# A change to a kernel

A Trainium2 kernel in raw Bass. Each change is traced through the code before it is run; then its result is given, and at the end why.

## The inputs

From the reference program:

~~~python
kernel_name = 'mk_perceiver_d2_seqx_r2_0c2e60'
~~~

The reference program's inputs, by name, type and shape:

~~~text
x: float32 [4, 128, 512]
ctx_1024: float32 [4, 2048, 512]
L0_xattn_Wq: float32 [512, 512]
L0_xattn_bq: float32 [512]
L0_xattn_Wk: float32 [512, 512]
L0_xattn_bk: float32 [512]
L0_xattn_Wv: float32 [512, 512]
L0_xattn_bv: float32 [512]
L0_xattn_Wo: float32 [512, 512]
L0_xattn_bo: float32 [512]
L0_attn_W_in: float32 [2320, 512]
L0_attn_conv_w: float32 [1280, 4]
L0_attn_conv_b: float32 [1280]
L0_attn_dt_bias: float32 [16]
L0_attn_A_log: float32 [16]
L0_attn_D_param: float32 [16]
L0_attn_norm_w: float32 [1024]
L0_attn_W_out: float32 [512, 1024]
L0_ffn_gate_w: float32 [8, 512]
L0_ffn_gate_b: float32 [8]
L0_ffn_expert_bias: float32 [8]
L0_ffn_w1: float32 [8, 512, 2048]
L0_ffn_b1: float32 [8, 2048]
L0_ffn_w2: float32 [8, 2048, 512]
L0_ffn_b2: float32 [8, 512]
L1_xattn_w_q: float32 [512, 512]
L1_xattn_b_q: float32 [512]
L1_xattn_w_kv: float32 [512, 1024]
L1_xattn_b_kv: float32 [1024]
L1_xattn_w_out: float32 [512, 512]
L1_xattn_b_out: float32 [512]
L1_attn_Wq: float32 [512, 512]
L1_attn_bq: float32 [512]
L1_attn_Wk: float32 [512, 512]
L1_attn_bk: float32 [512]
L1_attn_Wv: float32 [512, 512]
L1_attn_bv: float32 [512]
L1_attn_Wo: float32 [512, 512]
L1_attn_bo: float32 [512]
L1_ffn_gate_w: float32 [8, 512]
L1_ffn_w_gate: float32 [8, 256, 512]
L1_ffn_w_up: float32 [8, 256, 512]
L1_ffn_w_down: float32 [8, 512, 256]
~~~

## The kernel

This version passes the check below. Parts that the changes do not touch are left out, as marked.

~~~python
from contextlib import ExitStack
import math
import concourse.bass as bass
from concourse import mybir
F32 = mybir.dt.float32
ALU = mybir.AluOpType
ACT = mybir.ActivationFunctionType
AX = mybir.AxisListType
P = 128
B = 4
T = B * P
D = 512
KD = D // P
Z = 2048
ZB = 512
NZB = Z // ZB
# ... lines 17 to 25 left out
E = 8
# ... lines 27 to 29 left out
MORE = (T - 1) // P
TILES = E + MORE
# ... lines 32 to 53 left out
        self.ready, self.read = sems[0], dict(zip(("act", "dve", "exp"), sems[1:]))
        self.number, self.reader, self.count, self.at, self.before = {}, {}, {}, {}, {}
# ... lines 56 to 77 left out
def build(nc, a, out):
    ctx = ExitStack()
    with ctx:
# ... lines 81 to 102 left out
        csum_blk = sb("csum_blk", [P, B * NZB, KD])
# ... lines 104 to 117 left out
        ctx_raw = overlay("ctx_raw", 36 * KB, [P, NZB, KD, ZB])
        ctx_hi = overlay("ctx_hi", 4 * KB, [P, NZB, KD, ZB], F32R)
        ctx_lo = overlay("ctx_lo", 36 * KB, [P, NZB, KD, ZB], F32R)
# ... lines 121 to 187 left out
        tokens_at = [nc.dram_tensor(f"tokens_at{n}", ((TILES + 1) * P, D), F32, kind="Internal").ap() for n in range(2)]
# ... lines 189 to 221 left out
        ctx_loaded = [sem(f"ctx_loaded{j}") for j in range(NZB)]
# ... lines 223 to 230 left out
        k_moved = [sem(f"k_moved{j}") for j in range(NZB)]
# ... lines 232 to 357 left out
        PROLOGUE = NZB + ZC // 2
# ... lines 359 to 363 left out
        def kv_bank(tile):
            return tile % 8 if isinstance(tile, int) and tile < PROLOGUE else 7
        block = ctx.enter_context(nc.Block())
        @block.sync
        def _(sp):
            def wait_in_loop(semaphore, value):
                sp.wait_ge(semaphore, value)
                sp.sem_inc(sp_waited, 1)
            for b in range(B):
                sp.dma_start(X[:, b], a["x"][b]).then_inc(x_loaded[b], 16)
            sp.dma_start(wq0[:], a["wq0"]).then_inc(w0_loaded, 16)
            sp.dma_start(cols[:], a["cols"]).then_inc(consts_loaded, 16)
            sp.dma_start(bv0[:], a["bv0"]).then_inc(consts_loaded, 16)
            sp.dma_start(w_raw[:], a["w_kv0"]).then_inc(w_loaded, 16)
            for j in range(NZB):
                sp.dma_start(ctx_raw[:, j], a["ctxT"][0, j]).then_inc(ctx_loaded[j], 16)
            def move_k(k, g, j):
                wait_in_loop(k_read, k + 1)
                for r in range(4):
                    sp.dma_start(K_rows[g % 2][j * DK:(j + 1) * DK, r], K_tile[j % 2][r * DK:(r + 1) * DK])\
                      .then_inc(k_moved[j], 16)
            for j in range(NZB):
                move_k(j, 0, j)
            for i in range(2):
                move_k(NZB + i, 1, i)
            sp.wait_ge(zeros_made, 1)
# ... lines 390 to 396 stand in the diff
                        j = i - 8
                        wait_in_loop(kv_tile, b * 2 * H + (PROLOGUE + tiles_before(i) + 1))
                        sp.dma_start(ctx_raw[:, j], a["ctxT"][bass.ds(b + 1, 1), j].rearrange("o p k z -> (o p) k z"))\
                          .then_inc(ctx_loaded[j], 16)
            for i in range(2, H - G):
                move_k((B - 1) * H + NZB + i, i // 4 + 1, i % 4)
            sp.wait_ge(kv_tile, PROLOGUE + 2 * H * B - 12)
            for j in range(NZB):
                sp.wait_ge(k_moved[j], 64 * B * G)
            sp.dma_start(wo0, a["wo0"]).then_inc(wo0_loaded, 16)
            for dst, src in ((w_xbc, "w_xbc"), (w_zdt, "w_zdt"), (w_out, "w_out")):
                sp.dma_start(dst, a[src]).then_inc(wB_loaded, 16)
            sp.wait_ge(o_written, B * G + 2)
            sp.dma_start(rows[:], a["rows"]).then_inc(rows_loaded, 16)
            def quarter_loads(e, q):
                sp.dma_start(w1q[q], a["w1"][bass.ds(e, 1), q].rearrange("o p f -> (o p) f"))\
                  .then_inc(w1_loaded[q], 16)
                sp.dma_start(w2q[q], a["w2"][bass.ds(e, 1), q].rearrange("o p k f -> (o p) k f"))\
                  .then_inc(w2_loaded[q], 16)
            sp.wait_ge(gated_ready, B)
            for q in range(4):
                quarter_loads(0, q)
            sp.wait_ge(tiles2.read["dve"], tiles2.count[("mo", B - 1)])
            sp.dma_start(b2, a["b2"]).then_inc(b2_loaded, 16)
            for dst, src in ((ctx_head, "ctx_head"), (wqA, "wqA"), (wkA, "wkA"), (wvA, "wvA"), (woA, "woA")):
                sp.dma_start(dst, a[src]).then_inc(wD_loaded, 16)
            def token_rows(l, t):
                wait_in_loop(gathered[l], t)
                src = tokens_at[l].rearrange("(t p) d -> t p d", p=P)
                src = src[t] if isinstance(t, int) else src[bass.ds(t, 1)].rearrange("o p d -> (o p) d")
                sp.dma_start(rows_in, src).then_inc(rows_in_loaded[l], 16)
            def tile_loads(t, e):
                token_rows(0, t)
                for q in range(4):
                    wait_in_loop(h_written, t * 4 + q + 1)
                    wait_in_loop(quarter_done, t * 4 + q + 1)
# ... lines 433 to 442 stand in the diff
            for dst, src in ((wqB, "wqB"), (wkB, "wkB"), (wvB, "wvB"), (woB, "woB")):
                sp.dma_start(dst, a[src]).then_inc(wE_loaded, 16)
            sp.wait_ge(tiles3.ready, tiles3.number[("o3", B - 1)] + 1)
            def small_loads(n, e):
                for dst, src in ((wg[n], "wg"), (wu[n], "wu"), (wd[n], "wd")):
                    sp.dma_start(dst, a[src][bass.ds(e, 1)].rearrange("o p k f -> (o p) k f"))\
                      .then_inc(wF_loaded[n], 16)
            for n in range(2):
                sp.wait_ge(down_done, n + 1)
                small_loads(n, n)
# ... lines 453 to 459 stand in the diff
                    small_loads(n, i * 2 + n)
            sp.wait_ge(experts_known[1], 1)
            for t in range(E, TILES):
                token_rows(1, t)
                sp.wait_ge(down_done, t + 1)
                small_loads(t % 2, sp.value_load(expert_int[0:1, t - E:t - E + 1], min_val=0, max_val=E - 1))
            token_rows(1, TILES)
            for b in range(B):
                sp.wait_ge(out_copied[b % 2], b // 2 + 1)
                sp.dma_start(out[b], X[:, b]).then_inc(stored, 16)
            sp.wait_ge(stored, B * 16)
        @block.gpsimd
        def _(pool):
            def scatter_tokens(l):
                pool.wait_ge(zeros_stored, 2 * (TILES + 1) * 16)
                pool.wait_ge(slot_known[l], 1)
                for b in range(B):
                    pool.indirect_dma_start(tokens_at[l], bass.IndirectOffsetOnAxis(ap=slot_int[:, b:b + 1], axis=0),
                                            xn[:, b], None).then_inc(scattered[l], 16)
            def near_diagonal(m, start, keep, fill, pattern, channel, made, count):
                pool.memset(m, start).then_inc(made, 1)
                pool.wait_ge(made, count)
# ... lines 482 to 495 left out
            def queries(n, batch, g, splits):
                if not (isinstance(n, int) and n < 2):
                    pool.wait_ge(scores_ready, n * 8 - 8)
                pool.wait_ge(ctx_split, splits)
                for r in range(4):
                    d = slice(r * DK, (r + 1) * DK)
                    own = xn[d, batch, g * P:(g + 1) * P] if isinstance(batch, int) else \
                        xn[d, bass.ds(batch, 1), g * P:(g + 1) * P].rearrange("p o t -> p (o t)")
                    for j in range(NZB):
                        ins = pool.tensor_copy(q_rows[g % 2][j * DK:(j + 1) * DK, r], own)
                    ins.then_inc(q_copied, 1)
                    pool.wait_ge(q_copied, n * 4 + (r + 1))
                pool.sem_inc(q_ready, 1)
            def split_context(m, n):
                j, k = n // 2, slice(n % 2 * 2, n % 2 * 2 + 2)
                pool.wait_ge(ctx_hi_made, m + 1)
                pool.wait_ge(ctx_summed, m + 1)
                pool.tensor_tensor(ctx_lo[:, j, k], ctx_raw[:, j, k], ctx_hi[:, j, k].bitcast(F32), ALU.subtract)\
                    .then_inc(ctx_split, 1)
            for n in range(2 * NZB):
                split_context(n, n)
            for m in range(G):
                tiles1.wait_read(pool, ("q0", m))
            queries(0, 0, 0, 2 * NZB)
            queries(1, 0, 1, 2 * NZB)
# ... lines 521 to 527 stand in the diff
                    for n in range(half * NZB, (half + 1) * NZB):
                        split_context(b * 2 * NZB + (2 * NZB + n), n)
                    queries(b * G + (G + half), b + 1, half, b * 2 * NZB + (2 * NZB + (half + 1) * NZB))
            queries((B - 1) * G + 2, B - 1, 2, B * 2 * NZB)
            queries((B - 1) * G + 3, B - 1, 3, B * 2 * NZB)
            pool.wait_ge(o_written, B * G + 2)
            near_diagonal(upper[:], 1.0, ALU.is_ge, 0.0, [[1, P]], -1, masks_made, 1)
            near_diagonal(later[:], 1.0, ALU.is_gt, 0.0, [[-1, P]], 1, masks_made, 3)
            near_diagonal(causal[:], 0.0, ALU.is_gt, -MASK, [[0, 4], [-1, P]], 1, masks_made, 5)
            pool.memset(ones[:], 1.0).then_inc(masks_made, 1)
            pool.iota(count[:], [[1, P]], base=0, channel_multiplier=0, allow_small_or_imprecise_dtypes=True)\
                .then_inc(masks_made, 1)
            pool.iota(own[:], [[0, 8]], base=0, channel_multiplier=1, allow_small_or_imprecise_dtypes=True)\
                .then_inc(masks_made, 1)
            pool.wait_ge(tiles2.ready, tiles2.number[("o0", B - 1)] + 1)
            pool.memset(pre.rearrange("p m (b t) -> p m b t", b=B)[:, :, :, 0:TAPS - 1], 0.0)\
                .then_inc(pad_zero, 1)
            pool.wait_ge(rows_loaded, 16)
            for b in range(B):
                tiles2.wait_read(pool, ("xt", b, 1))
                pool.tensor_tensor(xD[:, b], xtok[:, b], row("d_param"), ALU.mult).then_inc(xD_ready, 1)
            tiles2.wait_ready(pool, ("gt", B - 1))
            pool.wait_ge(masks_made, 9)
# ... lines 551 to 563 left out
        def _(act):
# ... lines 565 to 572 left out
            def turn_read(tiles, st, dst):
                for b in range(B):
                    turn_read_one(tiles, st, dst, b)
            def turn_read_one(tiles, st, dst, b):
                tiles.wait_ready(act, (st, "turn", b))
                act.activation(dst[:, :, b * P:(b + 1) * P],
# ... lines 579 to 586 left out
            def k_tile(n, tile, g, j):
# ... lines 588 to 590 left out
                elif not (isinstance(n, int) and n == 0):
# ... lines 592 to 609 left out
            def context_rounded(batch, n):
                j, k = n // 2, slice(n % 2 * 2, n % 2 * 2 + 2)
                act.wait_ge(ctx_loaded[j], batch * 16 + 16)
                act.activation(ctx_hi[:, j, k], ctx_raw[:, j, k], ACT.Copy)\
                   .then_inc(ctx_hi_made, 1)
            def head(s, i, tile, b=None, before=True, partial=True, scores=True, project=True, more_context=True):
                if partial:
                    partial_output(s - 2)
                if before:
                    probs_read(s - 1, 0)
                if project:
                    k_tile(b * G + (i // 4 + 1), tile, (i // 4 + 1) % G, i % 4)
                if more_context and 10 <= i <= 13:
                    context_rounded(b + 1, 2 * (i - 10) + 1)
                if before:
                    probs_read(s - 1, 2)
                if scores:
                    exps(s, i)
                if more_context and 9 <= i <= 12:
                    context_rounded(b + 1, 2 * (i - 9))
            for n in range(2 * NZB):
                context_rounded(0, n)
            for j in range(NZB):
# ... lines 633 to 639 stand in the diff
                head((B - 1) * H + i, i, (B - 1) * 2 * H + PROLOGUE + tiles_before(i), B - 1, before=i <= H, scores=i < H,
                     project=i < H - G, more_context=False)
            turn_read(tiles2, "a0", xnT)
            std(1)
            turn_read(tiles2, "n1", xnT)
            act.wait_ge(pad_zero, 1)
            preb = pre.rearrange("p m (b t) -> p m b t", b=B)
            def conv_sigmoid(m):
                act.wait_ge(conv_acc, m + 1)
                if m >= 4:
                    act.wait_ge(conv_ready, m - 3)
                act.activation(sig[:, m % 4], conv[:, m], ACT.Sigmoid).then_inc(conv_sig, 1)
            for m in range(CB):
                tiles2.wait_ready(act, ("xbc", m))
                act.activation(preb[:, m, :, TAPS - 1:], ps[:, tiles2.bank(("xbc", m))].rearrange("p (b t) -> p b t", b=B),
                               ACT.Copy).then_inc(tiles2.read["act"], 1)
                if m >= 2:
                    conv_sigmoid(m - 2)
            conv_sigmoid(CB - 2)
            conv_sigmoid(CB - 1)
            act.wait_ge(dt_in, 1)
            act.activation(dts[:, 2], dts[:, 1], ACT.Exp, scale=-1.0).then_inc(dt_step_act, 1)
            act.wait_ge(dt_in, 2)
# ... lines 663 to 676 left out
            for n, (b, q) in enumerate(SEG):
                tiles2.wait_ready(act, ("seg", b, q))
                if n >= 4:
                    tiles2.wait_ready(act, ("y", b - 1, 1))
                act.activation(decay[:, n % 4], ps[:, tiles2.bank(("seg", b, q))], ACT.Exp)\
                   .then_inc(tiles2.read["act"], 1)
            for b in range(B):
                act.wait_ge(gated_ready, b + 1)
                step(act.activation(sqj, gated[:, b], ACT.Square, accum_out=small[:, 4, b:b + 1]))
            act.sem_inc(sq_ready, 1)
            act.wait_ge(dt_in, 3)
            act.activation(small[:, 6], small[:, 5], ACT.Sqrt).then_inc(sq_ready, 1)
            for b in range(B):
                for f in range(2):
                    tiles2.wait_ready(act, ("gturn", b, f))
                    act.activation(gT[:, 4 * f:4 * f + 4, b * P:(b + 1) * P],
                                   ps[:, tiles2.bank(("gturn", b, f))].rearrange("p (k t) -> p k t", k=4),
                                   ACT.Copy).then_inc(tiles2.read["act"], 1)
            std(2)
            turn_read(tiles2, "n2", xnT)
            tiles2.wait_ready(act, "oneT")
            act.activation(onehotT, ps[0:E, tiles2.bank("oneT")], ACT.Copy).then_inc(tiles2.read["act"], 1)
            def tile_tokens(l, t):
# ... lines 700 to 706 stand in the diff
                    for m in range(4):
                        ins = act.activation(hT[q % 2][:, m], ps[:, q % 2, m * P:(m + 1) * P], ACT.Relu,
                                             bias=w1q[q][:, KD * FQ + m:KD * FQ + m + 1])
                    ins.then_inc(h_written, 1)
                tile_tokens(0, t + 1)
            act.wait_ge(combined[0], TILES + 1)
            for b in range(B):
                act.activation(X[:, b], ps[:, 4 + b], ACT.Copy).then_inc(x_copied, 1)
            def small_attention(st, norm, kbias, wait_w):
                std(norm)
                turn_read(tiles3, "n" + st, xnT)
                for m in range(G):
                    tiles3.wait_ready(act, ("k" + st, m))
                    act.activation(kT[:, m], ps[:, tiles3.bank(("k" + st, m))], ACT.Identity,
                                   bias=col(kbias, m)).then_inc(tiles3.read["act"], 1)
                base = 0 if st == "3" else B * G
                def exps(b, r):
                    n = b * 4 + r
                    act.wait_ge(sm_max, base + n + 1)
                    if b >= 2:
                        tiles3.wait_ready(act, ("t" + st, b - 2, r))
                    for g in range(G):
# ... lines 729 to 758 left out
                        for r in following:
                            exps(b + 1, r)
                        turned_read(b, 0)
                        turned_read(b, 2)
                    else:
                        turned_read(b, 0)
                        for r in following[:1]:
                            exps(b + 1, r)
                        turned_read(b, 2)
                        for r in following[1:]:
                            exps(b + 1, r)
                values_read(B - 1)
            row0v = small[:, 4:8]
            small_attention("3", 3, "bk1", 9)
            small_attention("4", 4, "bk2", 9)
            std(5)
            turn_read(tiles3, "n5", xnT)
            act.wait_ge(choice_ready, 1)
            act.activation(topv[:, 1], topv[:, 0], ACT.Sigmoid).then_inc(choice_ready, 1)
            def gate(t):
                act.wait_ge(gu_tile, t * 2 + 1)
                act.wait_ge(hu_ready, t + 1)
                act.activation(sgF, ps[:, 0, 0:IB * P].rearrange("p (m s) -> p m s", m=IB), ACT.Sigmoid)\
# ... lines 782 to 788 stand in the diff
            act.wait_ge(combined[1], TILES + 1)
            for b in range(0, B, 2):
                act.activation(X[:, b], ps[:, 4 + b], ACT.Copy).then_inc(out_copied[0], 1)
        @block.vector
        def _(dve):
            steps = [0]
            def step(ins):
                steps[0] += 1
                ins.then_inc(dve_step, 1)
                dve.wait_ge(dve_step, steps[0])
            def last_step(ins):
                steps[0] += 1
                ins.then_inc(dve_step, 1)
            def rsqrt(v, r, t):
                step(dve.reciprocal(r, r))
                step(dve.tensor_tensor(t, v, r, ALU.mult))
                step(dve.tensor_tensor(t, t, r, ALU.mult))
                step(dve.tensor_scalar(t, t, -0.5, 1.5, ALU.mult, ALU.add))
                step(dve.tensor_tensor(r, r, t, ALU.mult))
            def layernorm(n, with_stats=True):
                if with_stats:
                    for b in range(B):
                        if n == 0:
# ... lines 812 to 822 left out
                for b in range(B):
                    dve.tensor_scalar(xn[:, b], X[:, b], mv[:, b, 0:1], small[:, 1, b:b + 1],
                                      ALU.subtract, ALU.mult).then_inc(xn_ready[n], 1)
            def add_output(tiles, st, bias=None):
                if bias is not None:
                    for b in range(B):
                        ins = dve.tensor_tensor(X[:, b], X[:, b], row(bias), ALU.add)
                    step(ins)
                for b in range(B):
                    tiles.wait_ready(dve, (st, b))
                    ins = dve.tensor_tensor(X[:, b], ps[:, tiles.bank((st, b))], X[:, b], ALU.add)
                    ins.then_inc(tiles.read["dve"], 1)
                    if b >= 1:
                        tiles.wait_read(dve, (st, b - 1))
                        dve.bn_stats(stats[:, b - 1], X[:, b - 1])
                tiles.wait_read(dve, (st, B - 1))
                step(dve.bn_stats(stats[:, B - 1], X[:, B - 1]))
            dve.wait_ge(consts_made, 8)
            layernorm(0)
            for n in range(2):
                dve.wait_ge(w_hi_made, n + 1)
                dve.tensor_tensor(w_lo[:, n], w_raw[:, n], w_hi[:, n].bitcast(F32), ALU.subtract).then_inc(w_split, 1)
            dve.wait_ge(consts_loaded, 32)
# ... lines 846 to 852 stand in the diff
                context_sum(0, n)
            for m in range(G):
                if m == G // 2:
                    for n in range(NZB, 2 * NZB):
                        context_sum(0, n)
                tiles1.wait_ready(dve, ("q0", m))
                dve.tensor_scalar(xn[:, :, m * P:(m + 1) * P],
                                  ps[:, tiles1.bank(("q0", m))].rearrange("p (b t) -> p b t", b=B), col("bq0", m), QSCALE,
                                  ALU.add, ALU.mult).then_inc(tiles1.read["dve"], 1)
            tiles1.wait_read(dve, ("q0", G - 1))
            def v_tile(tile, v, pair):
                dve.wait_ge(kv_tile, tile + 1)
                dve.tensor_tensor(V[pair][:, 2 * v:2 * v + 2], ps[:, kv_bank(tile)].rearrange("p (c d) -> p c d", c=2),
                                  bv0[:, pair * 2 * P:(pair + 1) * 2 * P].unsqueeze(1).to_broadcast([P, 2, 2 * P]),
                                  ALU.add).then_inc(v_read, 1)
            def maxima(s, i):
                for c in range(2):
                    dve.wait_ge(scores_ready, 2 * s + c + 1)
                    ins = dve.tensor_reduce(negmax[:, i % 2, 1 + c:2 + c], ps[:, 2 * c:2 * c + 2], AX.XY, ALU.max)
                ins.then_inc(max_part, 1)
                dve.wait_ge(max_part, s + 1)
                dve.tensor_scalar(negmax[:, i % 2, 0:1], negmax[:, i % 2, 1:2], negmax[:, i % 2, 2:3], -1.0,
                                  ALU.max, ALU.mult).then_inc(max_ready, 1)
# ... lines 876 to 886 left out
            def group_output(n, g, batch):
                dve.wait_ge(folded, n * 4 + 4)
                dst = xn[:, batch, g * P:(g + 1) * P] if isinstance(batch, int) else \
                    xn[:, bass.ds(batch, 1), g * P:(g + 1) * P].rearrange("p o t -> p (o t)")
                dve.tensor_tensor(dst.rearrange("p (h d) -> p h d", h=4),
                                  ps[:, 6, g % 2 * P:(g % 2 + 1) * P].rearrange("p (h d) -> p h d", h=4),
                                  osum[:, 2].unsqueeze(2).to_broadcast([P, 4, DK]), ALU.mult).then_inc(o_written, 1)
            def head(s, i, tile, b=None, before=True, partial=True, scores=True, project=True, values=True,
                     more_context=True):
                if scores:
                    maxima(s, i)
                if partial and i % 4 == 1:
                    group_output(b * G + (i // 4 - 1), i // 4 - 1, b)
                if before:
                    probs_read(s - 1, 1)
                if more_context and 10 <= i <= 13:
                    context_sum(b + 1, 2 * (i - 10) + 1)
                if before:
                    probs_read(s - 1, 3)
                if more_context and 9 <= i <= 12:
                    context_sum(b + 1, 2 * (i - 9))
                if before and i % 4 == 0:
                    row_factors(b * G + (i // 4 - 1), i // 4 - 1)
                if values:
                    for k, v in enumerate(value_tiles(i)[0]):
                        v_tile(tile + (1 + k if project else k), v, value_tiles(i)[1])
            for j in range(NZB):
                v_tile(3 * j + 1, 2 * j, 0)
# ... lines 915 to 921 stand in the diff
                head((B - 1) * H + i, i, (B - 1) * 2 * H + PROLOGUE + tiles_before(i), B - 1, before=i <= H,
                     scores=i < H, project=i < H - G, values=i < 8, more_context=False)
            dve.wait_ge(rows_loaded, 16)
            dve.wait_ge(masks_made, 9)
            add_output(tiles2, "o0", "bo0")
            layernorm(1, with_stats=False)
            preb = pre.rearrange("p m (b t) -> p m b t", b=B)
            def silu(m):
                dve.wait_ge(conv_sig, m + 1)
                dve.tensor_tensor(conv[:, m], conv[:, m], sig[:, m % 4], ALU.mult).then_inc(conv_ready, 1)
            for m in range(CB):
                cm = conv[:, m].rearrange("p (b t) -> p b t", b=B)
                tiles2.wait_read(dve, ("xbc", m))
                step(dve.tensor_scalar(cm, preb[:, m, :, 0:P], col("conv_w", m * TAPS), col("conv_b", m),
                                       ALU.mult, ALU.add))
                for k in range(1, TAPS):
                    ins = dve.scalar_tensor_tensor(cm, preb[:, m, :, k:k + P], col("conv_w", m * TAPS + k), cm,
                                                   ALU.mult, ALU.add)
                    if k < TAPS - 1:
                        step(ins)
                ins.then_inc(conv_acc, 1)
                if m >= 1:
                    silu(m - 1)
# ... lines 945 to 1098 left out
                ins.then_inc(pick_ready[l], 1)
            def put_tile(l):
                dve.tensor_scalar(put[:], slot_row, own[:, 0:1], None, ALU.is_equal).then_inc(put_ready[l], 1)
            def first_tile(tiles, l):
                pick_tile(l)
                tiles.wait_ready(dve, "slot_row")
                dve.tensor_copy(slot_row, ps[:, tiles.bank("slot_row")]).then_inc(tiles.read["dve"], 1)
                tiles.wait_read(dve, "slot_row")
                put_tile(l)
                for y in (y_hi, y_lo):
                    ins = dve.tensor_scalar(y[:], xn[:, 0], 0.0, None, ALU.mult)
                ins.then_inc(y_written[l], 1)
            def next_put(l, t):
                dve.wait_ge(combined[l], t + 1)
                dve.tensor_scalar(own[:, 0:1], own[:, 0:1], float(P), None, ALU.add).then_inc(tile_step[l], 1)
                dve.wait_ge(tile_step[l], t + 1)
                put_tile(l)
            def tile_output(l, t):
                dve.tensor_copy(y_hi[:], ps[:, 2]).then_inc(y_rounded[l], 1)
                dve.wait_ge(y_rounded[l], t + 1)
                dve.tensor_tensor(y_lo[:], ps[:, 2], y_hi[:].bitcast(F32), ALU.subtract).then_inc(y_written[l], 1)
            step(dve.tensor_scalar(own[:, 0:1], own[:, 0:1], -float(P), None, ALU.add))
            first_tile(tiles2, 0)
# ... lines 1122 to 1128 stand in the diff
            def small_attention(st, norm, qbias, vbias, obias):
                layernorm(norm, with_stats=(st == "3"))
                for m in range(G):
                    tiles3.wait_ready(dve, ("q" + st, m))
                    dve.tensor_scalar(qT[:, m], ps[:, tiles3.bank(("q" + st, m))], col(qbias, m),
                                      1.0 if st == "3" else QSCALE, ALU.add, ALU.mult)\
                       .then_inc(tiles3.read["dve"], 1)
                S4 = lambda v: v.rearrange("p (h z) -> p h z", h=4)
                for b in range(B):
                    ins = dve.tensor_tensor(X[:, b], X[:, b], row(obias), ALU.add)
                last_step(ins)
                def value_read(b):
                    tiles3.wait_ready(dve, ("v" + st, b))
                    dve.tensor_tensor(vt[:, b], ps[:, tiles3.bank(("v" + st, b))], row(vbias), ALU.add)\
                       .then_inc(tiles3.read["dve"], 1)
                def score_max(b, r):
                    tiles3.wait_ready(dve, ("s" + st, b, r))
                    dve.tensor_reduce(row_max[:, r], S4(ps[:, tiles3.bank(("s" + st, b, r))]), AX.X, ALU.max,
                                      negate=True).then_inc(sm_max, 1)
                def turned_read(b, r):
                    tiles3.wait_ready(dve, ("t" + st, b, r))
                    dve.tensor_copy(prT[:, r], ps[:, tiles3.bank(("t" + st, b, r))]).then_inc(tiles3.read["dve"], 1)
                def output_added(b):
# ... lines 1152 to 1202 left out
                        output_added(b)
                    tiles3.wait_read(dve, ("o" + st, b))
                    ins = dve.bn_stats(stats[:, b], X[:, b])
                step(ins)
            small_attention("3", 3, "bq1", "bv1", "bo1")
            small_attention("4", 4, "bq2", "bv2", "bo2")
            layernorm(5, with_stats=False)
            gating(tiles3, "gate1", False)
            dve.sem_inc(choice_ready, 1)
            dve.wait_ge(choice_ready, 2)
            step(dve.tensor_scalar(own[:, 0:1], own[:, 0:1], -float(TILES * P), None, ALU.add))
            route_tokens(tiles3, 1)
            def small_expert(t):
                dve.wait_ge(g_sig, t + 1)
                dve.wait_ge(down_done, t + 2)
                dve.tensor_tensor(huF, ps[:, 0, 0:IB * P].rearrange("p (m s) -> p m s", m=IB), sgF, ALU.mult)\
                   .then_inc(hu_step, 1)
                dve.wait_ge(hu_step, t + 1)
                dve.wait_ge(gu_tile, t * 2 + 2)
                dve.tensor_tensor(huF, huF, ps[:, 1, 0:IB * P].rearrange("p (m s) -> p m s", m=IB), ALU.mult)\
                   .then_inc(hu_ready, 1)
                next_put(1, t)
# ... lines 1225 to 1231 stand in the diff
            dve.wait_ge(combined[1], TILES + 1)
            for b in range(1, B, 2):
                dve.tensor_copy(X[:, b], ps[:, 4 + b]).then_inc(out_copied[1], 1)
        @block.tensor
        def _(pe):
            def turn(tiles, st, src, wait):
                for b in range(B):
                    wait(b)
                    tiles.wait_free(pe, (st, "turn", b))
                    for k in range(KD):
                        ins = pe.transpose(ps[:, tiles.bank((st, "turn", b)), k * P:(k + 1) * P],
                                           src[:, b, k * P:(k + 1) * P], ident[:])
                    ins.then_inc(tiles.ready, 1)
            def by_channel(tiles, key, w, m, xT, width=P):
                tiles.wait_free(pe, key)
                for k in range(KD):
                    ins = pe.matmul(ps[:, tiles.bank(key)], w[:, k, m * P:(m + 1) * P], xT[:, k],
                                    start=(k == 0), stop=(k == KD - 1))
                ins.then_inc(tiles.ready, 1)
            def by_token(tiles, key, xT, b, w, lo, hi, chunks=KD):
                tiles.wait_free(pe, key)
                for k in range(chunks):
# ... lines 1254 to 1275 left out
            def wait_v(count):
                if not (isinstance(count, int) and count == 0):
# ... lines 1278 to 1329 left out
            def head(s, i, n, tile, v0, before=True, partial=True, scores=True, project=True, more_values=True):
# ... lines 1331 to 1340 left out
                if project:
                    if i % H >= 12:
                        pe.wait_ge(ctx_split, n * 2 + (2 * NZB + 2 * (i % H - 12) + 2))
                    if last_was_v:
                        wait_v(v0)
                    else:
                        pe.wait_ge(k_read, s + NZB)
# ... lines 1348 to 1353 left out
                if vt:
                    pe.wait_ge(k_read, s + (NZB + 1))
# ... lines 1356 to 1358 left out
                if len(vt) > 1:
                    wait_v(v0 + 1)
                    project_v(tile + 2, vt[1], pair)
                if before:
                    values(s - 1, i - 1, n + (i - 1) // 4, 3)
            pe.wait_ge(w_split, 2)
            for j in range(NZB):
                if j == 1:
                    tiles1.wait_read(pe, ("q0", G - 1))
                pe.wait_ge(ctx_split, 2 * j + 2)
                if j == 3:
                    wait_v(1)
                project_k(3 * j, 0, j)
                if j == 2:
                    pe.wait_ge(k_read, 1)
                if j == 3:
                    wait_v(2)
                project_v(3 * j + 1, 2 * j, 0)
                if j == 3:
                    pe.wait_ge(k_read, 2)
                project_v(3 * j + 2, 2 * j + 1, 0)
            pe.wait_ge(k_read, NZB)
            pe.wait_ge(fold_made, 3)
# ... lines 1382 to 1388 stand in the diff
            for i in range(2, H + 2):
                head((B - 1) * H + i, i, (B - 1) * G, (B - 1) * 2 * H + PROLOGUE + tiles_before(i),
                     (B - 1) * H + ZC // 2 + values_before(i), before=i <= H, scores=i < H, project=i < H - G,
                     more_values=i < 8)
            turn(tiles2, "a0", xn, lambda b: pe.wait_ge(o_written, B * G + 2))
            tiles2.wait_read(pe, ("a0", "turn", B - 1))
            pe.wait_ge(wo0_loaded, 16)
            for b in range(B):
                by_token(tiles2, ("o0", b), xnT, b, wo0, 0, D)
            turn(tiles2, "n1", xn, lambda b: pe.wait_ge(xn_ready[1], b + 1))
            tiles2.wait_read(pe, ("n1", "turn", B - 1))
            pe.wait_ge(wB_loaded, 48)
            for m in range(CB):
                by_channel(tiles2, ("xbc", m), w_xbc, m, xnT)
            for b in range(B):
                by_token(tiles2, ("dt", b), xnT, b, w_zdt, DI, DI + H)
            for b in range(B):
                for f in range(2):
                    by_token(tiles2, ("z", b, f), xnT, b, w_zdt, f * 512, (f + 1) * 512)
            for b in range(B):
                for f in range(2):
                    key = ("xt", b, f)
                    pe.wait_ge(conv_ready, 4 * f + 4)
# ... lines 1412 to 1496 left out
                ins.then_inc(combined[l], 1)
            def hidden(t, q):
                pe.wait_ge(w1_loaded[q], t * 16 + 16)
                pe.wait_ge(h_written, t * 4 + q + 3)
                for m in range(4):
                    for k in range(KD):
                        ins = pe.matmul(ps[:, q % 2, m * P:(m + 1) * P], w1q[q][:, k * FQ + m * P:k * FQ + (m + 1) * P],
                                        xg[:, k], start=(k == 0), stop=(k == KD - 1))
                ins.then_inc(h_quarter, 1)
            def project(t, q):
                pe.wait_ge(w2_loaded[q], t * 16 + 16)
                pe.wait_ge(h_written, t * 4 + q + 5)
                if q == 0:
                    pe.wait_ge(y_written[0], t + 1)
                for m in range(4):
                    ins = pe.matmul(ps[:, 2], hT[q % 2][:, m], w2q[q][:, m],
                                    start=(q == 0 and m == 0), stop=(q == 3 and m == 3))
                ins.then_inc(quarter_done, 1)
            tiles2.wait_read(pe, "oneT")
            slot_product(tiles2, 0)
            gather(0)
            pe.wait_ge(b2_loaded, 16)
# ... lines 1519 to 1525 stand in the diff
                    if q < 3:
                        hidden(t, q + 1)
                    else:
                        turn_tokens(0, t + 1)
                    if q == 0:
                        combine(0, t)
                    project(t, q)
            combine(0, TILES)
            pe.wait_ge(xg_ready[0], TILES + 1)
            def small_attention(st, norm, wq, wk, wv, wo, kvT):
                turn(tiles3, "n" + st, xn, lambda b: pe.wait_ge(xn_ready[norm], b + 1))
                tiles3.wait_read(pe, ("n" + st, "turn", B - 1))
                pe.wait_ge(*((wD_loaded, 5 * 16) if st == "3" else (wE_loaded, 4 * 16)))
                for m in range(G):
                    by_channel(tiles3, ("q" + st, m), wq, m, xnT)
                for m in range(G):
                    by_channel(tiles3, ("k" + st, m), wk, m, kvT)
                by_token(tiles3, ("v" + st, 0), kvT, 0, wv, 0, D)
                tiles3.wait_read(pe, ("q" + st, G - 1))
                tiles3.wait_read(pe, ("k" + st, G - 1))
                def scores(b):
                    t = slice(b * P, (b + 1) * P)
# ... lines 1548 to 1610 left out
            turn(tiles3, "n5", xn, lambda b: pe.wait_ge(xn_ready[5], b + 1))
            tiles3.wait_read(pe, ("n5", "turn", B - 1))
            g1 = cols[:, COL["gate1"][0]:COL["gate1"][1]].rearrange("p (k e) -> p k e", k=KD)
            for b in range(B):
                by_token(tiles3, ("gate1", b), xnT, b, g1, 0, E)
            rank_products(tiles3, 1)
            slot_product(tiles3, 1)
            gather(1)
            for b in range(B):
                pe.matmul(ps[:, 4 + b], ident[:], X[:, b], start=True, stop=True)
            def small_expert(t, i, n):
                pe.wait_ge(wF_loaded[n], i * 48 + 48)
                pe.wait_ge(xg_ready[1], t + 1)
                pe.wait_ge(hu_ready, t + 1)
                for bank, w in ((0, wg[n]), (1, wu[n])):
                    for m in range(IB):
                        for k in range(KD):
                            ins = pe.matmul(ps[:, bank, m * P:(m + 1) * P], w[:, k, m * P:(m + 1) * P], xg[:, k],
                                            start=(k == 0), stop=(k == KD - 1))
                    ins.then_inc(gu_tile, 1)
                turn_tokens(1, t + 1)
                combine(1, t)
                pe.wait_ge(hu_ready, t + 2)
# ... lines 1634 to 1640 stand in the diff
            combine(1, TILES)
def _cols(v):
    return v.reshape(-1, 128).T
def _chunks(w):
    i, o = w.shape
    return w.reshape(i // 128, 128, o).transpose(1, 0, 2)
def kernel(**inputs):
    import numpy as np
    import concourse.bacc as bacc
    from concourse import mybir as _mybir
    from concourse.bass_utils import run_bass_kernel_spmd
    v = {k: np.asarray(x) for k, x in inputs.items()}
    kvw, kvb = v["L1_xattn_w_kv"], v["L1_xattn_b_kv"]
    ctx = v["ctx_1024"]
    w_in = v["L0_attn_W_in"].T
    d_xbc, d_dt = DI, DI + CB * P
    arrays = {
        "x": v["x"],
        "ctxT": ctx.reshape(B, NZB, ZB, KD, P).transpose(0, 1, 4, 3, 2),
        "ctx_head": ctx[:, :P].reshape(B, P, KD, P).transpose(3, 2, 0, 1).reshape(P, KD, T),
        "wq0": _chunks(v["L0_xattn_Wq"].T),
        "w_kv0": np.stack([_chunks(v[n].T) for n in ("L0_xattn_Wk", "L0_xattn_Wv")], axis=1),
        "bv0": np.broadcast_to(v["L0_xattn_bv"], (P, D)),
# ... lines 1664 to 1698 left out
~~~

## The check

Each version is built for the chip and then run in the instruction-level simulator with its race detector on. The run must end, and the outputs must be finite and agree with the reference within bounds. A version can fail by a data race, a semaphore race, a deadlock, NaN or inf, wrong values, a read of memory that it has not written, or a refusal by the build. The simulator fills memory that was never written with NaN and refuses most reads of bytes that still belong to an earlier tile. The race detector takes semaphore waits and drains, with what follows from them, as order. Queue order serves between TensorE's matmuls and transposes, except in the row-tile case below; on another engine it does not order a compute instruction's write after an earlier compute instruction's read, whatever the distance. It also counts as data races, when nothing orders them, two engines on one PSUM bank and 32-partition quadrant, reads included; two matmuls from different row tiles of one tiling mode into one bank and quadrant; and two Pool instructions in which different Q7 cores both read or both write the same 16 partitions, the cores being counted from each operand's start partition. A wait on an engine's compute instruction covers its earlier compute instructions. Most reads of SBUF or PSUM bytes last written under another tensor's name are refused, padding included.

## Change 1, to the kernel above

~~~diff
--- before.py
+++ after.py
@@ -390,7 +390,7 @@
             for to in tokens_at:
                 for t in range(TILES + 1):
                     sp.dma_start(to[t * P:(t + 1) * P], zeros[:]).then_inc(zeros_stored, 16)
-            with sp.Fori(0, B - 1) as b:
+            for b in range(0, B - 1):
                 for i in range(2, H + 2):
                     move_k(b * H + (NZB + i), (i // 4 + 1) % G, i % 4)
                     if 8 <= i < 8 + NZB:
@@ -433,10 +433,10 @@
                     quarter_loads(e, q)
             sp.wait_ge(scattered[0], 16 * B)
             tiles2.wait_read(sp, "slot_row")
-            with sp.Fori(1, E) as t:
+            for t in range(1, E):
                 tile_loads(t, t)
             sp.wait_ge(experts_known[0], 1)
-            with sp.Fori(E, TILES) as t:
+            for t in range(E, TILES):
                 tile_loads(t, sp.value_load(expert_int[0:1, bass.ds(t - E, 1)], min_val=0, max_val=E - 1))
             token_rows(0, TILES)
             sp.wait_ge(h_written, 4 * TILES + 4)
@@ -453,7 +453,7 @@
             sp.wait_ge(scattered[1], 16 * B)
             tiles3.wait_read(sp, "slot_row")
             token_rows(1, 1)
-            with sp.Fori(1, E // 2) as i:
+            for i in range(1, E // 2):
                 for n in range(2):
                     token_rows(1, i * 2 + n)
                     wait_in_loop(down_done, i * 2 + n + 1)
@@ -521,7 +521,7 @@
             pool.wait_ge(w_split, 2)
             pool.memset(zeros[:], 0.0).then_inc(zeros_made, 1)
             pool.wait_ge(zeros_made, 1)
-            with pool.Fori(0, B - 1) as b:
+            for b in range(0, B - 1):
                 queries(b * G + 2, b, 2, b * 2 * NZB + 2 * NZB)
                 queries(b * G + 3, b, 3, b * 2 * NZB + 2 * NZB)
                 for half in range(2):
@@ -633,7 +633,7 @@
                 k_tile(0, 3 * j, 0, j)
             head(0, 0, PROLOGUE, 0, before=False, partial=False, more_context=False)
             head(1, 1, PROLOGUE + tiles_before(1), 0, partial=False, more_context=False)
-            with act.Fori(0, B - 1) as b:
+            for b in range(0, B - 1):
                 for i in range(2, H + 2):
                     head(b * H + i, i, b * 2 * H + (PROLOGUE + tiles_before(i)), b)
             for i in range(2, H + 2):
@@ -700,7 +700,7 @@
                 act.wait_ge(gathered[l], t + 1)
                 act.activation(xg, ps[:, 3].rearrange("p (k s) -> p k s", k=KD), ACT.Copy).then_inc(xg_ready[l], 1)
             tile_tokens(0, 0)
-            with act.Fori(0, TILES) as t:
+            for t in range(0, TILES):
                 for q in range(4):
                     act.wait_ge(h_quarter, t * 4 + q + 1)
                     act.wait_ge(quarter_done, t * 4 + q + 3)
@@ -782,7 +782,7 @@
                    .then_inc(g_sig, 1)
                 tile_tokens(1, t + 1)
             tile_tokens(1, 0)
-            with act.Fori(0, TILES // 2) as i:
+            for i in range(0, TILES // 2):
                 for n in range(2):
                     gate(i * 2 + n)
             gate(TILES - 1)
@@ -846,7 +846,7 @@
             def context_sum(batch, n):
                 j, k = n // 2, slice(n % 2 * 2, n % 2 * 2 + 2)
                 dve.wait_ge(ctx_loaded[j], batch * 16 + 16)
-                dst = csum_blk[:, j, k] if isinstance(batch, int) else \
+                dst = csum_blk[:, batch * NZB + j, k] if isinstance(batch, int) else \
                     csum_blk[:, bass.ds(batch * NZB + j, 1), k].rearrange("p o k -> p (o k)")
                 dve.tensor_reduce(dst, ctx_raw[:, j, k], AX.X, ALU.add).then_inc(ctx_summed, 1)
             for n in range(NZB):
@@ -915,7 +915,7 @@
                 v_tile(3 * j + 2, 2 * j + 1, 0)
             head(0, 0, PROLOGUE, before=False, partial=False, more_context=False)
             head(1, 1, PROLOGUE + tiles_before(1), partial=False, more_context=False)
-            with dve.Fori(0, B - 1) as b:
+            for b in range(0, B - 1):
                 for i in range(2, H + 2):
                     head(b * H + i, i, b * 2 * H + (PROLOGUE + tiles_before(i)), b)
             for i in range(2, H + 2):
@@ -1122,7 +1122,7 @@
             step(dve.tensor_reduce(csum[:].rearrange("p k b -> p b k"),
                                    csum_blk[:].rearrange("p (b n) k -> p b k n", b=B), AX.X, ALU.add))
             dve.sem_inc(csum_ready, 1)
-            with dve.Fori(0, TILES) as t:
+            for t in range(0, TILES):
                 next_put(0, t)
                 dve.wait_ge(quarter_done, t * 4 + 8)
                 tile_output(0, t)
@@ -1225,7 +1225,7 @@
                 dve.wait_ge(down_done, t + 3)
                 tile_output(1, t)
             first_tile(tiles3, 1)
-            with dve.Fori(0, TILES // 2) as i:
+            for i in range(0, TILES // 2):
                 for n in range(2):
                     small_expert(i * 2 + n)
             small_expert(TILES - 1)
@@ -1382,7 +1382,7 @@
             wait_v(ZC // 2)
             head(0, 0, 0, PROLOGUE, ZC // 2, before=False, partial=False)
             head(1, 1, 0, PROLOGUE + tiles_before(1), ZC // 2 + values_before(1), partial=False)
-            with pe.Fori(0, B - 1) as b:
+            for b in range(0, B - 1):
                 for i in range(2, H + 2):
                     head(b * H + i, i, b * G, b * 2 * H + (PROLOGUE + tiles_before(i)),
                          b * H + (ZC // 2 + values_before(i)))
@@ -1519,7 +1519,7 @@
             for b in range(B):
                 pe.matmul(ps[:, 4 + b], ident[:], X[:, b], start=True, stop=False)
                 pe.matmul(ps[:, 4 + b], onehotT[:, b * P:(b + 1) * P], b2, start=False, stop=True)
-            with pe.Fori(0, TILES) as t:
+            for t in range(0, TILES):
                 pe.wait_ge(xg_ready[0], t + 1)
                 hidden(t, 0)
                 for q in range(4):
@@ -1634,7 +1634,7 @@
                 for m in range(IB):
                     ins = pe.matmul(ps[:, 2], huF[:, m], wd[n][:, m], start=(m == 0), stop=(m == IB - 1))
                 ins.then_inc(down_done, 1)
-            with pe.Fori(0, TILES // 2) as i:
+            for i in range(0, TILES // 2):
                 for n in range(2):
                     small_expert(i * 2 + n, i, n)
             small_expert(TILES - 1, TILES // 2, 0)
~~~

### Trace

1. The hunks, in order.
   - SP: the loop over `b` (k_moved, ctx_loaded, ctx_raw), the loops over `t` for layer 0 (tile_loads, value_load of expert_int), and the loop over `i` for layer 1 (token_rows, small_loads) go from `Fori` to `range`.
   - Pool: the loop over `b` (queries, split_context).
   - ACT: loops over `b` (head), `t` (h_written) and `i` (gate).
   - DVE: the index of csum_blk for an int batch changes; loops over `b`, `t` and `i`.
   - PE: loops over `b` (head), `t` (hidden, project, combine) and `i` (small_expert).

2. Trip counts. B=4, so `range(0, B - 1)` gives 0, 1, 2, as `Fori(0, B - 1)` does. T=512 gives MORE = 511 // 128 = 3 and TILES=11. SP's layer 0 takes t=1..7 and then 8..10; the other engines take t=0..10. In layer 1, `range(0, TILES // 2)` is 0..4 with n=0,1, tiles 0..9, and `small_expert(TILES - 1)` is tile 10. SP's `range(1, E // 2)` is 1..3, experts 2..7. All counts agree with the old loops and with each other.

3. Which helpers change branch once the index is a Python int? `context_sum` is the telling one. The old int branch wrote `csum_blk[:, j, k]`, right only for batch 0. The unrolled head calls `context_sum(b + 1, ...)` with batches 1, 2, 3. The new line writes `csum_blk[:, batch * NZB + j, k]`: batch 0 gives 0..3, batch 1 gives 4..7, and batch 3 with j=3 gives 15, the last of B * NZB = 16. The reader is `csum_blk[:].rearrange("p (b n) k -> p b k n", b=B)`, with block b*4+n. Every block is still written once per k half: i=9..12 gives n=0,2,4,6 and i=10..13 gives n=1,3,5,7. The shape is [P, 2], equal to the rearranged dynamic form. Without this hunk blocks 4..15 would be unwritten; with it the place closes.

4. Are there other int branches? Pool `queries` skips its wait if `isinstance(n, int) and n < 2`. In the loop the smallest n is b*G+2 = 2, so it waits for scores_ready >= 2*8-8 = 8, as before. At b=2, half=1, n = 8+5 = 13 and the wait is 96. `own` with an int batch is `xn[d, batch, g * P:(g + 1) * P]`, batches 0..3, the same partitions and columns as the dynamic slice. The peeled `queries((B - 1) * G + 2, B - 1, ...)` takes this branch with batch 3.

5. DVE `group_output` with an int batch writes `xn[:, batch, g * P:...]`. For i=5, b=1 this is n=4+0, g=0, batch 1, waiting folded >= 20. That is the same place the dynamic slice named. For i=17, g=3: n = b*4+3. Consistent.

6. `kv_bank(tile)` gives `tile % 8` only for an int below PROLOGUE = NZB + ZC // 2. Is a loop tile below it? Tiles in heads are b*2*H + PROLOGUE + tiles_before(i) or more, with b >= 0, and tiles_before counts earlier tiles. So every one is at least PROLOGUE and the bank stays 7. PE, ACT and DVE use the same function, so no bank moves.

7. ACT `k_tile` has `elif not (isinstance(n, int) and n == 0)`. The head passes n = b*G + (i // 4 + 1); at b=0, i=2 that is 1, so the skip is not taken. PE `wait_v` skips only an int count of 0; the loop passes at least ZC // 2 + values_before(2), which is above zero. The bodies at 588-590, 1278-1329 and 876-886 are left out; the peeled final batch calls the same helpers with Python ints, which shows that ints are legal operands there, while the guards that are printed single out only the first values.

8. Semaphore thresholds. SP `move_k(b * H + (NZB + i), ...)`: b=0, i=2 waits for k_read >= 7, following the prologue's k=4 and 5. At b=2, i=17 it is k=53, and the peeled tail continues with k = 48+4+2 = 54. The context load waits for kv_tile at b*2*H + PROLOGUE + ... and increments ctx_loaded[j]; ACT and DVE wait for (b+1)*16+16 = 32, 48, 64. Unrolling changes no number.

9. Is anything counted in Python while tracing inside these bodies? DVE `steps[0]` is advanced by `step`. The loop bodies printed, `maxima`, `group_output`, `context_sum`, `next_put`, `tile_output`, `small_expert`, use `then_inc` with computed values instead. ACT's `gate` and PE's `hidden` and `project` do too. No count gets out of step.

10. Does removing the back edge take an ordering away? The engines ran separate loops with no block barrier printed. At the trip boundary in DVE layer 0, does `y_hi` at t+1 overwrite data still read? `next_put` waits combined[0] >= t+2 at tile t+1; PE's `combine(0, t+1)` sits after the y_written wait of `project(t+1, 0)` or before it, with the previous y handled by then. The read of y_hi by the y_lo subtract carries y_written; PE's first project at t+1 waits `y_written[0], t + 2`, and DVE then waits quarter_done >= (t+1)*4+8, which is after that. The semaphore chain orders both the ps[:, 2] reads and the y_hi reuse without a branch.

11. The attention boundary, i=17 of b to i=2 of b+1, is the same kind as the printed transition from the third trip to the peeled batch, and within a trip the heads already follow with no branch. For negmax[:, i % 2], 17 then 2 alternates 1, 0. `max_ready` and `scores_ready` values run on in s, b*16+17 then b*16+18. No slot is used twice in succession.

12. DMA operands with static indices. `a["ctxT"][bass.ds(b + 1, 1), j]` gives batches 1..3 of 4. `bass.ds(e, 1)` with an int is already used by `quarter_loads(0, q)`. `token_rows` picks `src[t]` for ints, a [128, 512] block, t up to 11 of TILES+1 = 12. `expert_int[0:1, bass.ds(t - E, 1)]` is columns 0..2, a [1, 1] read by value_load after experts_known[0]. The layer 1 tail has three value loads in a Python loop already, so three more of that form bring only six in all.

13. Size: the code is longer, but no SBUF or PSUM allocation grows. The Trainium skill, in its advanced engine details, describes instruction caching with 256-instruction lines; a longer straight stream affects fetching, not results. Name shadowing: `b`, `t` and `i` were bound by `Fori ... as` in the same scopes, and later loops rebind them.

14. Weighing: the riskiest new access is the int-indexed write to csum_blk for batches 1..3, closed by `dst = csum_blk[:, batch * NZB + j, k]`. The remaining doubt is an int-only guard in left-out helper lines. The forecast is that the unrolled version performs the same instruction sequence and passes.

Verdict before the run: it passes the check (chance of passing: 93 in 100).

### Result

The version passed the check. It also gave the right result on a Trainium2 chip.

## Why change 1 passed

A near version read memory that it had not written, or went out of bounds:

~~~text
RuntimeError: Attempt to read data for sbuf tensor csum_blk (id: 19) accessed memory that's partially uninitialized
~~~

From that version to this one:

~~~diff
--- before.py
+++ after.py
@@ -847,5 +847,5 @@
                 j, k = n // 2, slice(n % 2 * 2, n % 2 * 2 + 2)
                 dve.wait_ge(ctx_loaded[j], batch * 16 + 16)
-                dst = csum_blk[:, j, k] if isinstance(batch, int) else \
+                dst = csum_blk[:, batch * NZB + j, k] if isinstance(batch, int) else \
                     csum_blk[:, bass.ds(batch * NZB + j, 1), k].rearrange("p o k -> p (o k)")
                 dve.tensor_reduce(dst, ctx_raw[:, j, k], AX.X, ALU.add).then_inc(ctx_summed, 1)
~~~

Unrolling makes `batch` a Python int inside `head`, so `context_sum(b + 1, ...)` now takes the int branch for batches 1, 2 and 3. The near version's branch there was `csum_blk[:, j, k]`, right for batch 0 only. Every batch then rewrites blocks 0..3, and blocks 4..15 of `csum_blk` stay unwritten. The single reader printed, the `tensor_reduce` over `csum_blk[:].rearrange("p (b n) k -> p b k n", b=B)`, covers all 16 blocks. Its read is likely the one refused; the message names `csum_blk` and "partially uninitialized" but not the instruction.

The changed line `csum_blk[:, batch * NZB + j, k]` gives block 0..3 for batch 0 and 12..15 for batch 3, the same places as the dynamic form with `bass.ds(batch * NZB + j, 1)`. Per batch, n = 0..7 fills both k halves of four blocks, so all B * NZB = 16 blocks are written before the reduce.

The deciding rule is the checker's: most reads of memory never written are refused. The index itself comes from the code. The printed tests for particular int values, `n < 2` in `queries`, `n == 0` in `k_tile`, `count == 0` in `wait_v` and `tile < PROLOGUE` in `kv_bank`, exclude every value the unrolled loops pass. The int branches on `batch` in `queries` and `group_output` and on `t` in `token_rows` are now taken, and each uses its index. Trip counts and semaphore targets keep their old values.

The trace in hindsight. The forecast was right. Step 3 decided it: it found that the int branch was meant for batch 0, computed blocks 4..15 as lost without the hunk, and followed the new index up to block 15, which the near version's message supports. Steps 4 to 7 and 12 covered the other printed int tests. Steps 7 and 9 rested partly on left-out helper bodies, such as `row_factors`, and step 14 kept that doubt open; the passing run settles it for this kernel, for the guards as well as for Python-side counting. The result also settles that the static operands of step 12 build and run, on the chip as well as in the simulator.

To carry over. When a hardware loop is unrolled into a Python loop, look at every `isinstance(..., int)` branch the body reaches and check that its int form uses the index, for each value the loop now passes, and does not assume the first one.
